# Expert output weighting moved from the final combine into the block epilogue, with each routing weight carried beside its scattered token row

A Trainium2 kernel in raw Bass, reviewed for correctness before it was run.

## The reference

~~~python
import numpy as np
import jax
import jax.numpy as jnp
def _softmax(x, axis=-1):
    return jax.nn.softmax(x, axis=axis)
def _gelu(x):
    return jax.nn.gelu(x, approximate=True)
def _silu(x):
    return jax.nn.silu(x)
def _sigmoid(x):
    return jax.nn.sigmoid(x)
def _layernorm(x, axis=-1, eps=1e-05):
    m = jnp.mean(x, axis=axis, keepdims=True)
    v = jnp.var(x, axis=axis, keepdims=True)
    return (x - m) / jnp.sqrt(v + eps)
def _scatter_add(tgt, idx, src, axis=0):
    return tgt.at[idx].add(src)
def _segment_sum(src, seg, n):
    return jax.ops.segment_sum(src, seg, n)
kernel_name = 'mk_seq_preln_d1_jaxref_r8_62a4be'
def setup_inputs(seed: int=0):
    np.random.seed(seed)
    _w = jnp.asarray
    def _L0_attn_setup():
        import jax, jax.numpy as jnp
        import numpy as np
        import math
        NUM_BUCKETS = 32
        MAX_DISTANCE = 128
        N_HEADS = 16
        D_KV = 64
        def _relative_position_bucket(relative_position, num_buckets=NUM_BUCKETS, max_distance=MAX_DISTANCE):
            num_buckets //= 2
            relative_buckets = (relative_position > 0).astype(jnp.int32) * num_buckets
            rp = jnp.abs(relative_position)
            max_exact = num_buckets // 2
            is_small = rp < max_exact
            rp_large = max_exact + (jnp.log(jnp.maximum(rp, 1).astype(jnp.float32) / max_exact) / math.log(max_distance / max_exact) * (num_buckets - max_exact)).astype(jnp.int32)
            rp_large = jnp.minimum(rp_large, num_buckets - 1)
            return relative_buckets + jnp.where(is_small, rp, rp_large)
        def compute_bias(rel_bias, q_len, k_len):
            ctx = jnp.arange(q_len)[:, None]
            mem = jnp.arange(k_len)[None, :]
            buckets = _relative_position_bucket(mem - ctx)
            values = rel_bias[buckets]
            return jnp.transpose(values, (2, 0, 1))[None]
        key = jax.random.key(seed)
        ks = jax.random.split(key, 6)
        d_model, inner = (128, N_HEADS * D_KV)
        s = 0.02
        return {'hidden_states': jax.random.normal(ks[0], (2, 256, d_model), jnp.float32), 'Wq': jax.random.normal(ks[1], (d_model, inner), jnp.float32) * s, 'Wk': jax.random.normal(ks[2], (d_model, inner), jnp.float32) * s, 'Wv': jax.random.normal(ks[3], (d_model, inner), jnp.float32) * s, 'Wo': jax.random.normal(ks[4], (inner, d_model), jnp.float32) * s, 'rel_bias': jax.random.normal(ks[5], (NUM_BUCKETS, N_HEADS), jnp.float32) * s}
    _L0_attn_in = _L0_attn_setup()
    def _L0_ffn_setup():
        import jax, jax.numpy as jnp
        import numpy as np
        B, L, D = (4, 64, 128)
        E, TOP_K = (16, 4)
        F = 4 * D
        key = jax.random.key(seed)
        ks = jax.random.split(key, 6)
        scale = 0.02
        return {'x': jax.random.normal(ks[0], (B, L, D), jnp.float32), 'keys': jax.random.normal(ks[1], (E, D), jnp.float32), 'w1': jax.random.normal(ks[2], (E, F, D), jnp.float32) * scale, 'b1': jnp.zeros((E, F), jnp.float32), 'w2': jax.random.normal(ks[3], (E, D, F), jnp.float32) * scale, 'b2': jnp.zeros((E, D), jnp.float32), 'rw': jax.random.normal(ks[4], (E, D), jnp.float32) * scale, 'rb': jnp.zeros((E,), jnp.float32)}
    _L0_ffn_in = _L0_ffn_setup()
    _d = {'L0_attn_hidden_states': _L0_attn_in['hidden_states'], 'L0_attn_Wq': _L0_attn_in['Wq'], 'L0_attn_Wk': _L0_attn_in['Wk'], 'L0_attn_Wv': _L0_attn_in['Wv'], 'L0_attn_Wo': _L0_attn_in['Wo'], 'L0_attn_rel_bias': _L0_attn_in['rel_bias'], 'L0_ffn_keys': _L0_ffn_in['keys'], 'L0_ffn_w1': _L0_ffn_in['w1'], 'L0_ffn_b1': _L0_ffn_in['b1'], 'L0_ffn_w2': _L0_ffn_in['w2'], 'L0_ffn_b2': _L0_ffn_in['b2'], 'L0_ffn_rw': _L0_ffn_in['rw'], 'L0_ffn_rb': _L0_ffn_in['rb']}
    _x0 = _d['L0_attn_hidden_states']
    _d['L0_attn_hidden_states'] = jax.random.normal(jax.random.fold_in(jax.random.key(seed), 1), (8, 512, 128), dtype=_x0.dtype)
    del _x0
    return _d
def reference(L0_attn_hidden_states, L0_attn_Wq, L0_attn_Wk, L0_attn_Wv, L0_attn_Wo, L0_attn_rel_bias, L0_ffn_keys, L0_ffn_w1, L0_ffn_b1, L0_ffn_w2, L0_ffn_b2, L0_ffn_rw, L0_ffn_rb):
    def _L0_attn_ref(hidden_states, Wq, Wk, Wv, Wo, rel_bias):
        import jax, jax.numpy as jnp
        import numpy as np
        import math
        NUM_BUCKETS = 32
        MAX_DISTANCE = 128
        N_HEADS = 16
        D_KV = 64
        def _relative_position_bucket(relative_position, num_buckets=NUM_BUCKETS, max_distance=MAX_DISTANCE):
            num_buckets //= 2
            relative_buckets = (relative_position > 0).astype(jnp.int32) * num_buckets
            rp = jnp.abs(relative_position)
            max_exact = num_buckets // 2
            is_small = rp < max_exact
            rp_large = max_exact + (jnp.log(jnp.maximum(rp, 1).astype(jnp.float32) / max_exact) / math.log(max_distance / max_exact) * (num_buckets - max_exact)).astype(jnp.int32)
            rp_large = jnp.minimum(rp_large, num_buckets - 1)
            return relative_buckets + jnp.where(is_small, rp, rp_large)
        def compute_bias(rel_bias, q_len, k_len):
            ctx = jnp.arange(q_len)[:, None]
            mem = jnp.arange(k_len)[None, :]
            buckets = _relative_position_bucket(mem - ctx)
            values = rel_bias[buckets]
            return jnp.transpose(values, (2, 0, 1))[None]
        B, S, D = hidden_states.shape
        def split_heads(x):
            return x.reshape(B, S, N_HEADS, D_KV).transpose(0, 2, 1, 3)
        q = split_heads(hidden_states @ Wq)
        k = split_heads(hidden_states @ Wk)
        v = split_heads(hidden_states @ Wv)
        scores = jnp.einsum('bhqd,bhkd->bhqk', q, k)
        scores = scores + compute_bias(rel_bias, S, S)
        attn = jax.nn.softmax(scores, axis=-1)
        ctx = jnp.einsum('bhqk,bhkd->bhqd', attn, v)
        ctx = ctx.transpose(0, 2, 1, 3).reshape(B, S, N_HEADS * D_KV)
        return ctx @ Wo
    def _L0_ffn_ref(x, keys, w1, b1, w2, b2, rw, rb):
        import jax, jax.numpy as jnp
        import numpy as np
        B, L, D = (4, 64, 128)
        E, TOP_K = (16, 4)
        F = 4 * D
        diff = x[:, :, None, :] - keys
        dist2 = jnp.sum(diff * diff, axis=-1)
        logits = -dist2 + jnp.einsum('bld,ed->ble', x, rw) + rb
        topv, topi = jax.lax.top_k(logits, TOP_K)
        w = jax.nn.softmax(topv, axis=-1)
        hidden = jax.nn.gelu(jnp.einsum('bld,efd->blef', x, w1) + b1, approximate=False)
        exp_out = jnp.einsum('blef,edf->bled', hidden, w2) + b2
        sel = jnp.take_along_axis(exp_out, topi[..., None], axis=2)
        fused = jnp.sum(w[..., None] * sel, axis=2)
        return fused
    x = L0_attn_hidden_states
    x = x + _L0_attn_ref(_layernorm(x, axis=-1), L0_attn_Wq, L0_attn_Wk, L0_attn_Wv, L0_attn_Wo, L0_attn_rel_bias)
    x = x + _L0_ffn_ref(_layernorm(x, axis=-1), L0_ffn_keys, L0_ffn_w1, L0_ffn_b1, L0_ffn_w2, L0_ffn_b2, L0_ffn_rw, L0_ffn_rb)
    return x
_drawn_inputs = setup_inputs
def setup_inputs(seed=0):
    import zlib
    import numpy as np
    out = dict(_drawn_inputs(seed))
    spreads = {'L0_ffn_b1': (0.0, 1.648), 'L0_ffn_b2': (0.0, 0.433), 'L0_ffn_rb': (0.0, 2.0)}
    factors = {'L0_attn_Wq': 8.0,
     'L0_attn_Wk': 8.0,
     'L0_attn_Wv': 6.119,
     'L0_attn_Wo': 6.143,
     'L0_attn_rel_bias': 8.0,
     'L0_ffn_rw': 64.0,
     'L0_ffn_w1': 5.314,
     'L0_ffn_w2': 2.98}
    for name, (base, spread) in spreads.items():
        noise = np.random.default_rng([zlib.crc32(name.encode()), seed]).standard_normal(out[name].shape)
        drawn = base * np.exp(spread * noise) if base else spread * noise
        out[name] = jnp.asarray(drawn.astype(out[name].dtype))
    for name, factor in factors.items():
        out[name] = (out[name] * factor).astype(out[name].dtype)
    return out
~~~

## The kernel before

This version passed the check below.

Parts that the change does not touch are left out, as marked.

~~~python
from contextlib import ExitStack
import concourse.bass as bass
from concourse import mybir
F32 = mybir.dt.float32
F32R = mybir.dt.float32r
BF16 = mybir.dt.bfloat16
U32 = mybir.dt.uint32
I32 = mybir.dt.int32
ALU = mybir.AluOpType
ACT = mybir.ActivationFunctionType
AX = mybir.AxisListType
P = 128
DH = 64
TC = 4
TOP = 4
EPS = 1e-5
BIG = 3.0e38
def layer_kernel(nc, x, wq, wk, wv, wo, rel_bias, onehot, ident, expert_no, before_tok, region, home_row, pad,
                 block_no, segs, experts, b2, keys_t, rw_t, rb, out):
    T, D = x.shape
    S = TC * P
    NB = T // S
    LAST = NB - 1
    NCH = T // P
    H = wq.shape[1] // DH
    NPR = H // 2
    NE = rb.shape[1]
    F = experts.shape[2] * P // (P + D + 1)
    FC = F // P
    NBUCKET = rel_bias.shape[0]
    ROLL = 2 * S
    STRIP = S + (TC - 1) * P
    NEAR = 3 * P
    FAR = (STRIP - NEAR) // 2
    VW = 2 * P
    TILES = 2 * TC
    CHUNKS = NPR * TILES
    VISITS = NPR * TC
    BK = P // TC
    BC = 2
    BLK = BC * P
    REGION = T + BLK
    UN = 8
    NBLK = (T * TOP + NE * (BLK - 1)) // BLK
    NTAB = -(-NBLK // UN) * UN
    REST = (NBLK - 1) // UN
    END = NBLK - REST * UN
    EARLY = 4 * UN
    FULL = NB - 2
    assert EARLY <= (FULL * S * TOP - NE * (BLK - 1)) // BLK
    NLATE = NTAB - EARLY
    PEEL = 3 * UN
    LEAD = 4
    LAG = 2
    BCH = 512 // BLK
    W2, B1, B2 = F, 2 * F, 2 * F + FC
    EW = B2 + D
    SUMS = TOP * TC
    YB = 2
    JOIN = NBLK - (NB - 2) * TOP
    LD_EX = NE * 2 * 16
    LD_R = 9 * 16
    SLOT, SHIFT = REGION // BLK, BLK.bit_length() - 1
    assert REGION % BLK == 0
    with ExitStack() as ctx:
        def sb(name, shape, dt=F32, stack=ctx):
            return stack.enter_context(nc.sbuf_tensor(name, shape, dt))
        def sem(name):
            return ctx.enter_context(nc.semaphore(name))
# ... lines 70 to 98 left out
        row_of = sb("row_of", [P, NLATE])
        lg = sb("lg", [P, TC, NE])
        top = sb("top", [P, TC, 8])
        idx = sb("idx", [P, TC, 8], U32)
        idxf = sb("idxf", [P, TC, TOP])
        diff = sb("diff", [P, TC, TOP])
        ev = sb("ev", [P, TC, TOP])
        esum = sb("esum", [P, TC])
        einv = sb("einv", [P, TC])
        wt = sb("wt", [P, NCH, TOP])
        picked = sb("picked", [P, TC, TOP, NE])
        mask = sb("mask", [P, TC, NE], BF16)
        ones_bf = sb("ones_bf", [P, P], BF16)
        before_bf = sb("before_bf", [P, P], BF16)
        free = sb("free", [P, TC, NE])
        slotf = sb("slotf", [P, TC, TOP])
        slot = sb("slot", [P, TC * TOP], I32)
        copies = sb("copies", [P, TC, 2, D + 1])
        PROBS = 2 * TC * S
        AHEAD = max(0, NE * EW - (H - 2) * STRIP)
        shared = sb("shared", [P, AHEAD + H * STRIP + PROBS])
        strips = shared[:, AHEAD:AHEAD + H * STRIP].rearrange("p (h m) -> p h m", h=H)
        prob = shared[:, AHEAD + H * STRIP:].rearrange("p (c h s) -> p c h s", c=TC, h=2)
        params = shared[:, 0:NE * EW]
        attn = ctx.enter_context(ExitStack())
        xn = xt[:].rearrange("p (c d) -> p c d", c=TC)
        xnt_hi = sb("xnt_hi", [P, S], F32R, attn)
# ... lines 126 to 141 left out
        stage.append(pt_e[:].rearrange("p h j q -> p (h j q)")[:, 0:H * DH])
        scratch = shared[:, AHEAD + H * STRIP:]
        onehot_sb = scratch[0:NBUCKET, 0:ROLL].rearrange("p (a m) -> p a m", a=2)
        roll_sb = scratch[0:H, ROLL:2 * ROLL].rearrange("p (a m) -> p a m", a=2)
        early_c = copies[:].rearrange("p c k d -> p (c k d)")
        before_sb = early_c[:, 0:P]
        far_sb = early_c[:, P:P + 2 * H].rearrange("p (a h) -> p a h", a=2)
        roll_dram = nc.dram_tensor("roll_dram", [H, ROLL], F32, kind="Internal").ap()
        pt_dram = nc.dram_tensor("pt_dram", [2, 2, P, TC, TC * 2 * BK], F32, kind="Internal").ap()
        xs_dram = nc.dram_tensor("xs_dram", [NE * REGION + BLK, D + 1], F32, kind="Internal").ap()
        y_dram = nc.dram_tensor("y_dram", [TOP * T, D], F32, kind="Internal").ap()
        y_rows = y_dram.rearrange("(n p k c) d -> n p k c d", p=P, k=TOP, c=TC)
        banks = [ctx.enter_context(nc.psum_tensor(f"bank{n}", [P, 512], F32)) for n in range(8)]
        ps_s, ps_t, ps_a, ps_o = banks[0:4], banks[4:6], banks[6], banks[7]
        ld_x0, ld_x1, ld_x, ld_c, ld_i, ld_w = sem("ld_x0"), sem("ld_x1"), sem("ld_x"), sem("ld_c"), sem("ld_i"), [sem(f"ld_w{n}") for n in "kqv"]
        ld_wo, roll_st, ld_strip = sem("ld_wo"), sem("roll_st"), [sem(f"ld_strip{g}") for g in range(H // TC)]
        ld_r, one_rdy, bf_rdy = sem("ld_r"), sem("one_rdy"), sem("bf_rdy")
        w_hi_rdy, w_lo_rdy = sem("w_hi_rdy"), sem("w_lo_rdy")
        roll_mm, roll_cp = sem("roll_mm"), sem("roll_cp")
# ... lines 161 to 176 left out
        diff_rdy, idxf_rdy, ev_rdy, es_rdy, ei_rdy, wt_rdy = (sem(n) for n in (
            "diff_rdy", "idxf_rdy", "ev_rdy", "es_rdy", "ei_rdy", "wt_rdy"))
        pick_rdy, mask_rdy, rank_rdy, free_rdy, carry_rdy, sel_rdy, slotf_rdy, slot_rdy = (sem(n) for n in (
            "pick_rdy", "mask_rdy", "rank_rdy", "free_rdy", "carry_rdy", "sel_rdy", "slotf_rdy", "slot_rdy"))
        copy_rdy, sent = sem("copy_rdy"), [sem("sent_even"), sem("sent_odd")]
        ld_ex, at_rdy, no_done, caps_rdy = sem("ld_ex"), sem("at_rdy"), sem("no_done"), sem("caps_rdy")
        plan_mm, planned = [sem(f"plan_mm{a}") for a in range(2)], [sem(f"planned{a}") for a in range(2)]
        attn.close()
        xbt_hi = sb("xbt_hi", [P, 2, BLK], F32R)
        xbt_lo = sb("xbt_lo", [P, 2, BLK], F32R)
        w1_hi = sb("w1_hi", [P, 2, F], F32R)
        w1_lo = sb("w1_lo", [P, 2, F], F32R)
        xb = sb("xb", [P, UN, BC, D + 1])
        home = sb("home", [P, UN, BC], I32)
        act_h = sb("act_h", [P, 2, FC, BLK])
        yb = sb("yb", [P, UN, BC, D])
        warm = sb("warm", [P, TC])
        pad_sb = sb("pad_sb", [P, BC * (D + 1)])
        pad_at = sb("pad_at", [1, NE], I32)
        yk = shared[:, NE * EW:NE * EW + YB * TOP * S].rearrange("p (a k c d) -> p a k c d", k=TOP, c=TC, d=D)
        ps_xt, ps_y, ps_h = banks[0], banks[1], (banks[2:4], banks[4:6])
        def hidden_bank(q, f):
            return ps_h[q % 2][f // BCH][:, f % BCH * BLK:(f % BCH + 1) * BLK]
        ld_pad = sem("ld_pad")
        pad_rdy, pads_sent = sem("pad_rdy"), sem("pads_sent")
        ld_xb = [sem(f"ld_xb{j}") for j in range(UN)]
        xbt_rdy, xbhi_rdy, xblo_rdy, w1hi_rdy, w1lo_rdy = (sem(n) for n in (
            "xbt_rdy", "xbhi_rdy", "xblo_rdy", "w1hi_rdy", "w1lo_rdy"))
        hh_rdy, gelu_rdy = sem("hh_rdy"), sem("gelu_rdy")
        y_mm, home_rdy, yb_rdy = sem("y_mm"), sem("home_rdy"), sem("yb_rdy")
        y_sent = [sem(f"y_sent{j}") for j in range(UN)]
        ld_y = [[sem(f"ld_y{a}_{k}") for k in range(TOP)] for a in range(YB)]
        summed = sem("summed")
        st_out = sem("st_out")
        FIRST, OTHERS = slice(0, VW), slice(VW, H * DH)
        def far_strips(a, first, end):
            return strips[:, first:end, a * (FAR + NEAR):a * (FAR + NEAR) + FAR]
        def far_bias(a, first, end):
            return far_sb[:, a, first:end].unsqueeze(2).broadcast_to([P, end - first, FAR])
        def pair_after(b, i, k):
            return divmod(b * NPR + i + k, NPR)
# ... lines 218 to 240 left out
        def route_act(act, n, stage_no):
# ... lines 242 to 244 left out
            else:
                act.wait_ge(diff_rdy, n + 1)
                act.activation(ev[:], diff[:], ACT.Exp).then_inc(ev_rdy, 1)
        def route_pe(pe, n, stage_no):
            to = route_bank(n)
# ... lines 250 to 267 left out
                mm.then_inc(rank_rdy, 1)
        SCATTERS = TC * TOP
        SENT = SCATTERS // 2 * 16
        def route_pool(pool, n, stage_no):
            if stage_no == "rstd":
                pool.wait_ge(ve2, n + 1)
                pool.tensor_tensor(rstd[:, 1], var_eps[:, 1], minus_half[:], ALU.pow).then_inc(rstd2, 1)
            elif stage_no == "weights":
                pool.wait_ge(ei_rdy, n + 1)
                pool.tensor_tensor(wt[:, n * TC:(n + 1) * TC, :], ev[:], einv[:].unsqueeze(2).broadcast_to([P, TC, TOP]),
                                   ALU.mult).then_inc(wt_rdy, 1)
            elif stage_no == "copy":
                if n == 0:
                    pool.wait_ge(ld_r, LD_R)
                pool.wait_ge(xn2, (n + 1) * TC)
                if n:
                    pool.wait_ge(sent[1], n * SENT)
                pool.nop(nofuse=True)
                pool.tensor_copy(copies[:, :, 1, 0:D], copies[:, :, 0, 0:D]).then_inc(copy_rdy, 1)
                pool.tensor_copy(copies[:, :, :, D], home_sb[:, bass.ds(n * TC, TC), 0:2]).then_inc(copy_rdy, 1)
            else:
                k, c = stage_no // TC, stage_no % TC
                if stage_no == 0:
                    pool.wait_ge(copy_rdy, n * 4 + 2)
                    pool.wait_ge(slot_rdy, n + 1)
                    pool.nop(nofuse=True)
                if k >= 2 and c == 0:
                    pool.wait_ge(sent[k % 2], n * SENT + SENT // 2)
                    pool.nop(nofuse=True)
                    pool.tensor_copy(copies[:, :, k % 2, D:D + 1], home_sb[:, bass.ds(n * TC, TC), k:k + 1])\
                        .then_inc(copy_rdy, 1)
                    pool.wait_ge(copy_rdy, n * 4 + k + 1)
                    pool.nop(nofuse=True)
                pool.indirect_dma_start(xs_dram, bass.IndirectOffsetOnAxis(
                    ap=slot[:, c * TOP + k:c * TOP + k + 1], axis=0), copies[:, c, k % 2, :], None).then_inc(sent[k % 2], 16)
        def moments_of(dve, n, q, stage_no, st, mv, ve):
            if stage_no == 0:
                for c in range(TC):
                    dve.bn_stats(stats[:, q, c, :], x_all[:, bass.ds(n * TC + c, 1), :]).then_inc(st, 1)
            elif stage_no == 1:
                dve.wait_ge(st, (n + 1) * TC)
                dve.nop(nofuse=True)
                for c in range(TC):
                    dve.bn_aggr(moments[:, q, c, :], stats[:, q, c, :]).then_inc(mv, 1)
            else:
                dve.wait_ge(mv, (n + 1) * TC)
                dve.tensor_scalar(var_eps[:, q], moments[:, q, :, 1], EPS, None, ALU.add).then_inc(ve, 1)
        def normalise(dve, n, q, to, ready, done):
            dve.wait_ge(ready, n + 1)
            for c in range(TC):
                dve.tensor_scalar(to[:, c, :], x_all[:, bass.ds(n * TC + c, 1), :], moments[:, q, c, 0:1],
                                  rstd[:, q, c:c + 1], ALU.subtract, ALU.mult).then_inc(done, 1)
        def route_dve(dve, n, stage_no):
            if stage_no == 0:
# ... lines 322 to 330 left out
            elif stage_no == 4:
                dve.wait_ge(l_rdy, n + 1)
                dve.tensor_tensor(lg[:], route_bank(n)[:, 0:TC * NE].rearrange("p (c e) -> p c e", e=NE),
                                  lconst[:].unsqueeze(1).broadcast_to([P, TC, NE]), ALU.add).then_inc(lg_rdy, 1)
            elif stage_no == 5:
                dve.wait_ge(lg_rdy, n + 1)
# ... lines 337 to 349 left out
            elif stage_no == 8:
                dve.wait_ge(idxf_rdy, n + 1)
                dve.tensor_tensor(picked[:], eno[:].unsqueeze(1).unsqueeze(1).broadcast_to([P, TC, TOP, NE]),
                                  idxf[:].unsqueeze(3).broadcast_to([P, TC, TOP, NE]), ALU.is_equal).then_inc(pick_rdy, 1)
            elif stage_no == 9:
                dve.wait_ge(pick_rdy, n + 1)
                with nc.allow_low_precision(reason="zeros and ones, exact"):
                    dve.tensor_reduce(mask[:], picked[:].rearrange("p c k e -> p c e k"), AX.X, ALU.add).then_inc(mask_rdy, 1)
            elif stage_no == 10:
                dve.wait_ge(ev_rdy, n + 1)
                dve.tensor_reduce(esum[:], ev[:], AX.X, ALU.add).then_inc(es_rdy, 1)
            elif stage_no == 11:
                dve.wait_ge(es_rdy, n + 1)
                dve.reciprocal(einv[:], esum[:]).then_inc(ei_rdy, 1)
            elif stage_no == 13:
                dve.wait_ge(rank_rdy, n + 1)
                dve.tensor_tensor(free[:], route_bank(n)[:, 0:TC * NE].rearrange("p (c e) -> p c e", e=NE),
                                  hist[:, n:n + 1, :].broadcast_to([P, TC, NE]), ALU.add).then_inc(free_rdy, 1)
            elif stage_no == 14:
                dve.wait_ge(free_rdy, n + 1)
# ... lines 370 to 372 left out
                dve.tensor_tensor(picked[:], picked[:], free[:].unsqueeze(2).broadcast_to([P, TC, TOP, NE]),
                                  ALU.mult).then_inc(sel_rdy, 1)
            elif stage_no == 15:
                dve.wait_ge(sel_rdy, n + 1)
                dve.tensor_reduce(slotf[:], picked[:], AX.X, ALU.add).then_inc(slotf_rdy, 1)
            else:
                dve.wait_ge(slotf_rdy, n + 1)
# ... lines 380 to 384 left out
        ROUTE_STAGES = 17
        caps = picked[:].rearrange("p c k e -> p (c k e)")[:, 0:FULL * NE]
        def plan_of(part):
            groups, blocks = (FULL, slice(0, EARLY)) if part == 0 else (NB, slice(EARLY, NTAB))
            return groups, groups * NE, blocks, blocks.stop - blocks.start, 0 if part else 1
        def plan_pe(pe, part, bank, stage_no):
            groups, q, blocks, nb, cap = plan_of(part)
            if stage_no == 0:
# ... lines 393 to 398 left out
                if cap:
                    mm = pe.matmul(bank[0:q, 2:3], caps, idn[:, 0:1], start=True, stop=True)
                mm.then_inc(plan_mm[part], 1)
            elif stage_no == 1:
                pe.wait_ge(planned[part], 5)
                pe.matmul(bank[0:q, 3:4], before_bf[0:q, 0:q], count[0:q, :], start=True, stop=True).then_inc(plan_mm[part], 1)
            else:
                pe.wait_ge(planned[part], 12)
                pe.matmul(bank[0:1, 64:64 + nb], segs_sb[0:q, 4:5], within[0:q, 0:nb], start=True, stop=True)
                pe.matmul(bank[0:1, 128:128 + nb], ones[0:q, 0:1], row_of[0:q, 0:nb], start=True, stop=True)\
                    .then_inc(plan_mm[part], 1)
        def plan_dve(dve, part, bank, stage_no):
            groups, q, blocks, nb, cap = plan_of(part)
            now = planned[part]
# ... lines 413 to 416 left out
            elif stage_no == 0:
                dve.wait_ge(plan_mm[part], 1)
                dve.scalar_tensor_tensor(fill[0:q, 0:2 + cap], bank[0:q, 0:2 + cap], 0.0, segs_sb[0:q, 0:2 + cap], ALU.add, ALU.add)\
                    .then_inc(now, 1)
# ... lines 421 to 424 left out
            elif stage_no == 1:
# ... lines 426 to 431 left out
                with nc.allow_low_precision(reason="small whole numbers, exact"):
                    dve.tensor_tensor(count[0:q, :], level[0:q, 0:1], level[0:q, 1:2], ALU.subtract).then_inc(now, 1)
                dve.tensor_tensor(start[0:q, :], level[0:q, 1:2], segs_sb[0:q, 3:4], ALU.add).then_inc(now, 1)
            elif stage_no == 2:
                dve.wait_ge(plan_mm[part], 2)
                dve.tensor_copy(first[0:q, :], bank[0:q, 3:4]).then_inc(now, 1)
                dve.tensor_tensor(ends[0:q, :], bank[0:q, 3:4], count[0:q, :], ALU.add).then_inc(now, 1)
                dve.wait_ge(now, 6)
                dve.tensor_tensor(base[0:q, :], start[0:q, :], bank[0:q, 3:4], ALU.subtract).then_inc(now, 1)
            elif stage_no == 3:
# ... lines 442 to 444 left out
                dve.scalar_tensor_tensor(within[0:q, 0:nb], blkno_sb[0:q, 0:nb], ends[0:q, :], within[0:q, 0:nb],
                                         ALU.is_lt, ALU.mult).then_inc(now, 1)
                dve.wait_ge(now, 11)
                dve.scalar_tensor_tensor(row_of[0:q, 0:nb], blkno_sb[0:q, 0:nb], base[0:q, :], within[0:q, 0:nb],
                                         ALU.add, ALU.mult).then_inc(now, 1)
            elif stage_no == 4:
                dve.wait_ge(plan_mm[part], 3)
                dve.tensor_copy(par_at[:, blocks], bank[0:1, 64:64 + nb]).then_inc(at_rdy, 1)
                dve.tensor_scalar(row_at[:, blocks], bank[0:1, 128:128 + nb], float(BLK), float(NE * REGION), ALU.mult, ALU.add)\
                    .then_inc(at_rdy, 1)
            else:
                dve.wait_ge(no_done, 1)
                dve.tensor_scalar(done[0:q, 1:2], ends[0:q, :], float(EARLY), None, ALU.min).then_inc(now, 1)
                dve.wait_ge(now, 13)
                dve.scalar_tensor_tensor(done[0:q, 0:1], first[0:q, :], float(EARLY), done[0:q, 1:2], ALU.min, ALU.subtract)\
                    .then_inc(now, 1)
        PLAN_DVE = {(LAST, 0): (1,), (LAST, 1): (3,)}
        PLAN_DVE_LATE = {(LAST - 1, NPR - 2): ("caps",), (LAST - 1, NPR - 1): (0,), (LAST, 0): (2,), (LAST, 1): (4,), (LAST, 2): (5,)}
        PLAN_PE = {(LAST - 1, NPR - 1): 0, (LAST, 0): 1, (LAST, 1): 2}
        ROUTE_DVE = {2: (0, 1, 2), 4: (7, 8, 9), 5: (15, 16)}
        ROUTE_DVE_LATE = {3: (4, 5, 6), 4: (13, 14), 5: (10, 11)}
        ROUTE_PE = {3: 0}
        ROUTE_PE_MID = {3: 1, 4: 2}
        ROUTE_ACT = {3: 0, 5: 1}
        ROUTE_POOL = {(2, 1): ("rstd",), (3, 2): ("copy",), (5, 3): ("weights",)}
        SCATTER_AT = [(5, 0), (5, 1)] + [(i, v) for i in (6, 7, 8, 9) for v in range(3)] + [(10, 0), (10, 1)]
        LAST_SCATTERS = [(i, v) for i in (5, 6) for v in range(TC)] + [(7, 0)]
        assert len(SCATTER_AT) == SCATTERS and NPR == 8
        def scatters_at(b, i, v):
            if 0 <= b - 2 < LAST - 1 and (i + NPR, v) in SCATTER_AT:
                yield b - 2, SCATTER_AT.index((i + NPR, v))
            if 0 <= b - 1 < LAST - 1 and (i, v) in SCATTER_AT:
                yield b - 1, SCATTER_AT.index((i, v))
            if b == LAST and (i, v) in LAST_SCATTERS:
                yield LAST - 1, LAST_SCATTERS.index((i, v))
        def starts(m, lag):
            return not isinstance(m, int) or m >= lag
        def load_at(eng, regs, table, it):
            for q in range(0, UN if regs else 0, 4):
# ... lines 484 to 511 left out
            load(REST)
            for j in range(END):
                step(REST * UN + j, j)
            drain()
        TAIL_PE = {6: 0, 7: 1, 9: 2}
        TAIL_ACT = {6: 0, 8: 1}
        TAIL_DVE = {5: (3,), 7: (4, 5, 6), 8: (7, 8, 9), 9: (10, 11, 13, 14), 10: (15, 16)}
        TAIL_POOL = {1: ("rstd",), 3: ("copy",)}
        TAIL_POOL.update({8 + q: (q,) for q in range(SCATTERS)})
        TAIL_POOL[10] = ("weights",) + TAIL_POOL[10]
        TAIL_PLAN_PE = {11: 0, 14: 1, 17: 2}
        TAIL_PLAN_DVE = {12: 0, 13: 1, 15: 2, 16: 3, 18: 4}
        PADS = 20
        def complete(n):
            return min(NBLK, max(EARLY + NE, (S * TOP * (n + 1) + NE * (BLK - 1)) // BLK))
        assert max(TAIL_POOL) < PEEL
        FETCH_FROM = JOIN + 3
        FETCH = {FETCH_FROM: range(YB)}
        STORE = {JOIN + (n + 1) * TOP + UN: n for n in range(NB) if JOIN + (n + 1) * TOP + UN < NBLK}
        LATE_STORES = len(STORE)
# ... lines 532 to 534 left out
        def _(sp):
            sp.dma_start(x_all[:, 0:TC, :], x[0:S].rearrange("(n p) d -> p n d", p=P)).then_inc(ld_x0, 16)
            sp.dma_start(onehot_sb, onehot.rearrange("n (a m) -> n a m", a=2)).then_inc(ld_c, 16)
            sp.dma_start(rb_sb[:], rel_bias).then_inc(ld_c, 16)
# ... lines 539 to 548 left out
            def load_expert(e):
                sp.dma_start(params[:, e * EW:e * EW + B2], experts[e]).then_inc(ld_ex, 16)
                sp.dma_start(params[:, e * EW + B2:(e + 1) * EW], b2[e:e + 1, :].broadcast_to([P, D])).then_inc(ld_ex, 16)
            load_strips(0)
            sp.dma_start(x_all[:, TC:2 * TC, :], x[S:2 * S].rearrange("(n p) d -> p n d", p=P)).then_inc(ld_x1, 16)
            for to, src in ((keys_sb, keys_t), (rw_sb, rw_t), (lrow, rb.broadcast_to([P, NE])), (eno, expert_no), (before_sb, before_tok),
                            (home_sb, home_row.rearrange("p (n k) -> p n k", k=TOP)),
# ... lines 556 to 589 left out
            def load_table():
                sp.wait_ge(c_rdy, NB * NPR)
                sp.dma_start(pad_sb[:], pad).then_inc(ld_pad, 16)
                sp.wait_ge(ld_pad, 16)
                sp.dma_start(xs_dram[NE * REGION:NE * REGION + BLK, :].rearrange("(p c) d -> p (c d)", c=BC), pad_sb[:])\
# ... lines 595 to 597 left out
            def fill_up():
                sp.wait_ge(pad_rdy, 1)
                for e in range(NE):
                    if e % 4 == 0:
                        sp.load(ends_at, pad_at[0:1, e:e + 4])
                    end = sp.snap(ends_at[e % 4], min_val=0, max_val=NE * REGION - BLK)
                    sp.dma_start(xs_dram[bass.ds(end, BLK), :].rearrange("(p c) d -> p (c d)", c=BC), pad_sb[:])\
                        .then_inc(pads_sent, 16)
            def block_rows(m, j):
                if isinstance(m, int) and m == UN:
                    load_table()
                if isinstance(m, int) and m == PADS:
                    fill_up()
                if not isinstance(m, int) or m >= UN:
                    sp.wait_ge(xbt_rdy, m - UN + 1)
                    sp.wait_ge(home_rdy, m - UN + 1)
                row = sp.snap(rows[LAG + j], min_val=0, max_val=NE * REGION)
                sp.dma_start(xb[:, j], xs_dram[bass.ds(row, BLK), :].rearrange("(p c) d -> p c d", c=BC)).then_inc(ld_xb[j], 16)
                if isinstance(m, int):
                    if m in FETCH:
                        for n in FETCH[m]:
                            fetch(n)
                    if m in STORE:
                        store(STORE[m])
                        fetch(STORE[m] + YB)
            def fetch(n):
                if n >= YB:
                    sp.wait_ge(summed, (n - YB + 1) * SUMS)
                for j in range(UN):
                    sp.wait_ge(y_sent[j], BC * 16 * -(-(complete(n) - j) // UN))
                for k in range(TOP):
                    sp.dma_start(yk[:, n % YB, k], y_rows[n, :, k]).then_inc(ld_y[n % YB][k], 16)
            def store(n):
                sp.wait_ge(summed, (n + 1) * SUMS)
                sp.dma_start(out[n * S:(n + 1) * S, :].rearrange("(n p) d -> p n d", p=P),
                             x_all[:, n * TC:(n + 1) * TC, :]).then_inc(st_out, 16)
            def rest():
                sp.wait_ge(at_rdy, 4)
# ... lines 636 to 669 left out
        def _(pool):
# ... lines 671 to 675 left out
            def rsqrt(n):
                pool.wait_ge(ve_rdy, n + 1)
                pool.tensor_tensor(rstd[:, 0], var_eps[:, 0], minus_half[:], ALU.pow).then_inc(rstd_rdy, 1)
            def normalise_probs(b, i, v):
                pool.wait_ge(rinv_rdy, b * VISITS + i * TC + v + 1)
# ... lines 681 to 708 left out
            def block_out(m, j):
                pool.wait_ge(home_rdy, m + 1)
                pool.wait_ge(yb_rdy, m + 1)
                pool.nop(nofuse=True)
                for c in range(BC):
# ... lines 714 to 720 left out
        def _(act):
# ... lines 722 to 748 left out
            def turned_hi(m, q):
                act.wait_ge(xbt_rdy, m + 1)
                act.activation(xbt_hi[:, q % 2, :], ps_xt[:, 0:BLK], ACT.Copy).then_inc(xbhi_rdy, 1)
            def expert_hi(m, q):
                w = act.snap(at[LAG + q], min_val=0, max_val=(NE - 1) * EW)
                act.activation(w1_hi[:, q % 2, :], params[:, bass.ds(w, F)], ACT.Copy).then_inc(w1hi_rdy, 1)
            def gelu(m, q):
                w = act.snap(at[LAG + q], min_val=0, max_val=(NE - 1) * EW)
                for f in range(FC):
                    if f % BCH == 0:
                        act.wait_ge(hh_rdy, m * (FC // BCH) + f // BCH + 1)
                    act.activation(act_h[:, q % 2, f, :], hidden_bank(q, f), ACT.Gelu,
                                   bias=params[:, bass.ds(w + (B1 + f), 1)]).then_inc(gelu_rdy, 1)
            def block_act(m, j):
                turned_hi(m, j)
# ... lines 764 to 846 left out
        def _(dve):
# ... lines 848 to 856 left out
            def scores(b, i, v, hh):
# ... lines 858 to 870 left out
                dve.tensor_tensor_reduce(prob[:, v, hh, :], score_bank(v, hh)[:], strips[:, 2 * i + hh, v * P:v * P + S],
                                         -1.0, BIG, ALU.add, ALU.min, nmax[:, n:n + 1]).then_inc(neg_rdy, 1)
            def reciprocal(b, i, v):
                dve.wait_ge(exp_rdy, b * CHUNKS + TILES * i + 2 * v + 2)
# ... lines 875 to 908 left out
            def residual(b):
                dve.wait_ge(o_rdy, b + 1)
                dve.tensor_tensor(x_all[:, bass.ds(b * TC, TC), :], ps_o[:].rearrange("p (c d) -> p c d", c=TC),
                                  x_all[:, bass.ds(b * TC, TC), :], ALU.add).then_inc(res_rdy, 1)
            def routing_constants(part):
                if part == 0:
                    dve.wait_ge(ld_r, LD_R)
                    dve.tensor_copy(before_bf[:], before_sb).then_inc(bf_rdy, 1)
                    dve.tensor_tensor(keys2[:], keys_sb[:], keys_sb[:], ALU.mult).then_inc(k2_rdy, 1)
                    dve.scalar_tensor_tensor(rk[:], keys_sb[:], 2.0, rw_sb[:], ALU.mult, ALU.add).then_inc(rk_rdy, 1)
                else:
                    dve.wait_ge(kk_rdy, 1)
# ... lines 921 to 945 left out
            def late_extras(b, i):
# ... lines 947 to 957 left out
                if exists(b - 1):
                    if i == 1:
                        residual(b - 1)
                    for stage_no in ROUTE_DVE_LATE.get(i, ()):
                        route_dve(dve, b - 1, stage_no)
                for stage_no in PLAN_DVE_LATE.get((b, i), ()):
                    plan_dve(dve, 0, aside_bank, stage_no)
            def combine(n, k):
                dve.wait_ge(ld_y[n % YB][k], 16 * (n // YB + 1))
                dve.wait_ge(wt_rdy, n + 1)
                for c in range(TC):
                    if k:
                        dve.wait_ge(summed, n * SUMS + (k - 1) * TC + c + 1)
                    here = x_all[:, n * TC + c, :]
                    dve.scalar_tensor_tensor(here, yk[:, n % YB, k, c, :], wt[:, n * TC + c, k:k + 1], here,
                                             ALU.mult, ALU.add).then_inc(summed, 1)
            at = [dve.alloc_register(f"v_at{j}") for j in range(LAG + UN)]
            def turned_lo(m, q):
                dve.wait_ge(xbhi_rdy, m + 1)
                dve.tensor_tensor(xbt_lo[:, q % 2, :], ps_xt[:, 0:BLK], xbt_hi[:, q % 2, :].bitcast(F32),
                                  ALU.subtract).then_inc(xblo_rdy, 1)
            def expert_lo(m, q):
                w = dve.snap(at[LAG + q], min_val=0, max_val=(NE - 1) * EW)
                dve.wait_ge(w1hi_rdy, m + 1)
                dve.tensor_tensor(w1_lo[:, q % 2, :], params[:, bass.ds(w, F)], w1_hi[:, q % 2, :].bitcast(F32),
                                  ALU.subtract).then_inc(w1lo_rdy, 1)
            def finish(m, q):
                j = q % UN
                w = dve.snap(at[LAG + q], min_val=0, max_val=(NE - 1) * EW)
                dve.wait_ge(ld_xb[j], 16 * ((m - j) // UN + 1) if isinstance(m, int) else (m - j) * (16 // UN) + 16)
                if not isinstance(m, int) or m >= UN:
                    dve.wait_ge(y_sent[j], (m - j) * (BC * 16 // UN))
                dve.tensor_copy(home[:, j, :], xb[:, j, :, D]).then_inc(home_rdy, 1)
                dve.wait_ge(y_mm, m + 1)
                dve.tensor_tensor(yb[:, j], ps_y[:, 0:BC * D].rearrange("p (c d) -> p c d", d=D),
                                  params[:, bass.ds(w + B2, D)].unsqueeze(1).broadcast_to([P, BC, D]), ALU.add)\
                    .then_inc(yb_rdy, 1)
            def block_dve(m, j):
                turned_lo(m, j)
                expert_lo(m, j)
                if isinstance(m, int):
                    for stage_no in TAIL_DVE.get(m, ()):
                        route_dve(dve, LAST, stage_no)
                    if m == min(TAIL_PLAN_DVE) - 1:
                        dve.wait_ge(carry_rdy, NB)
                        dve.tensor_copy(pad_at[:], hist[0:1, NB, :]).then_inc(pad_rdy, 1)
# ... lines 1004 to 1071 left out
        def _(pe):
# ... lines 1073 to 1227 left out
            def turn(m, q):
                j = q % UN
                if not isinstance(m, int) or m >= 1:
                    pe.wait_ge(xblo_rdy, m)
                pe.wait_ge(ld_xb[j], 16 * (m // UN + 1) if isinstance(m, int) else (m - j) * (16 // UN) + 16)
                for c in range(BC):
                    mm = pe.transpose(ps_xt[:, c * P:(c + 1) * P], xb[:, j, c, 0:D], idn[:])
# ... lines 1235 to 1248 left out
            def second(m, q):
                w = pe.snap(at[LAG + q], min_val=0, max_val=(NE - 1) * EW)
                if not isinstance(m, int) or m >= 1:
                    pe.wait_ge(yb_rdy, m)
                pe.wait_ge(gelu_rdy, m * FC + FC)
                for c in range(BC):
                    for f in range(FC):
                        mm = pe.matmul(ps_y[:, c * D:(c + 1) * D], act_h[:, q % 2, f, c * P:(c + 1) * P],
                                       params[:, bass.ds(w + (W2 + f * D), D)], start=(f == 0), stop=(f == FC - 1))
                mm.then_inc(y_mm, 1)
            def block_pe(m, j):
                turn(m, j)
# ... lines 1261 to 1374 left out
_INS = ["x", "wq", "wk", "wv", "wo", "rel_bias", "onehot", "ident", "expert_no", "before_tok", "region", "home_row", "pad",
         "block_no", "segs", "experts", "b2", "keys_t", "rw_t", "rb"]
def kernel(**inputs):
# ... lines 1378 to 1383 left out
    B, S, D = hs.shape
    NBUCKET, H = a["L0_attn_rel_bias"].shape
    E, F, _ = a["L0_ffn_w1"].shape
# ... lines 1387 to 1389 left out
    exact = half // 2
    dist = np.abs(off)
    far = exact + (np.log(np.maximum(dist, 1).astype(f32) / f32(exact)) / f32(math.log(128 / exact))
                   * f32(half - exact)).astype(np.int32)
    bucket = np.where(off > 0, half, 0) + np.where(dist < exact, dist, np.minimum(far, half - 1))
    onehot = (np.arange(NBUCKET)[:, None] == bucket[None, :]).astype(f32)
    batch, chunk = np.divmod(np.arange(B * S // 128), 4)
    home_row = (((batch[:, None] * 128 + np.arange(128)[:, None, None]) * 4 + np.arange(4)) * 4 + chunk[:, None])
    home_row = home_row.astype(f32).reshape(128, -1)
    pad = np.zeros((128, 2, D + 1), f32)
    pad[:, :, D] = 4 * B * S
    expert = np.arange(128) % E
    region = expert * (B * S + 256)
    segs = np.stack([255 - region, 255 - region, -region, (expert - E) * (B * S // 256 + 1),
                     expert * (F * 2 * D // 128 + F // 128 + D)], axis=1).astype(f32)
    arrays = {
        "x": hs.reshape(B * S, D),
        "wq": a["L0_attn_Wq"], "wk": a["L0_attn_Wk"], "wv": a["L0_attn_Wv"], "wo": a["L0_attn_Wo"],
        "rel_bias": a["L0_attn_rel_bias"], "onehot": onehot, "ident": np.eye(128, dtype=f32),
        "expert_no": np.tile(np.arange(E, dtype=f32), (128, 1)),
        "before_tok": np.triu(np.ones((128, 128), f32), 1), "region": np.tile(np.arange(E, dtype=f32) * (B * S + 256), (128, 1)),
# ... lines 1411 to 1421 left out
    args = [nc.dram_tensor(f"in_{k}", arrays[k].shape, mybir.dt.from_np(arrays[k].dtype), kind="ExternalInput").ap()
            for k in _INS]
    res = nc.dram_tensor("out_0", (B * S, D), F32, kind="ExternalOutput").ap()
# ... lines 1425 to 1428 left out
~~~

## The change

Each scattered token row grows by one column that holds its softmax routing weight, so a block arrives with its token data, home row and weight together. The block epilogue then writes `w * y + w * b2` straight into `yb`. The final combine becomes one plain add of four chunks per expert choice instead of four weighted operations. To have the weights ready before the first scatter, the softmax stages run earlier in the routing schedule and `wt` shrinks to a single batch.

~~~diff
--- before.py
+++ after.py
@@ -54,9 +54,10 @@
     LAG = 2
     BCH = 512 // BLK
     W2, B1, B2 = F, 2 * F, 2 * F + FC
     EW = B2 + D
-    SUMS = TOP * TC
+    SUMS = TOP
+    ROW = D + 2
     YB = 2
     JOIN = NBLK - (NB - 2) * TOP
     LD_EX = NE * 2 * 16
     LD_R = 9 * 16
@@ -104,17 +105,17 @@
         diff = sb("diff", [P, TC, TOP])
         ev = sb("ev", [P, TC, TOP])
         esum = sb("esum", [P, TC])
         einv = sb("einv", [P, TC])
-        wt = sb("wt", [P, NCH, TOP])
+        wt = sb("wt", [P, TC, TOP])
         picked = sb("picked", [P, TC, TOP, NE])
         mask = sb("mask", [P, TC, NE], BF16)
         ones_bf = sb("ones_bf", [P, P], BF16)
         before_bf = sb("before_bf", [P, P], BF16)
         free = sb("free", [P, TC, NE])
         slotf = sb("slotf", [P, TC, TOP])
         slot = sb("slot", [P, TC * TOP], I32)
-        copies = sb("copies", [P, TC, 2, D + 1])
+        copies = sb("copies", [P, TC, 2, ROW])
         PROBS = 2 * TC * S
         AHEAD = max(0, NE * EW - (H - 2) * STRIP)
         shared = sb("shared", [P, AHEAD + H * STRIP + PROBS])
         strips = shared[:, AHEAD:AHEAD + H * STRIP].rearrange("p (h m) -> p h m", h=H)
@@ -147,9 +148,9 @@
         before_sb = early_c[:, 0:P]
         far_sb = early_c[:, P:P + 2 * H].rearrange("p (a h) -> p a h", a=2)
         roll_dram = nc.dram_tensor("roll_dram", [H, ROLL], F32, kind="Internal").ap()
         pt_dram = nc.dram_tensor("pt_dram", [2, 2, P, TC, TC * 2 * BK], F32, kind="Internal").ap()
-        xs_dram = nc.dram_tensor("xs_dram", [NE * REGION + BLK, D + 1], F32, kind="Internal").ap()
+        xs_dram = nc.dram_tensor("xs_dram", [NE * REGION + BLK, ROW], F32, kind="Internal").ap()
         y_dram = nc.dram_tensor("y_dram", [TOP * T, D], F32, kind="Internal").ap()
         y_rows = y_dram.rearrange("(n p k c) d -> n p k c d", p=P, k=TOP, c=TC)
         banks = [ctx.enter_context(nc.psum_tensor(f"bank{n}", [P, 512], F32)) for n in range(8)]
         ps_s, ps_t, ps_a, ps_o = banks[0:4], banks[4:6], banks[6], banks[7]
@@ -185,14 +186,15 @@
         xbt_hi = sb("xbt_hi", [P, 2, BLK], F32R)
         xbt_lo = sb("xbt_lo", [P, 2, BLK], F32R)
         w1_hi = sb("w1_hi", [P, 2, F], F32R)
         w1_lo = sb("w1_lo", [P, 2, F], F32R)
-        xb = sb("xb", [P, UN, BC, D + 1])
+        xb = sb("xb", [P, UN, BC, ROW])
         home = sb("home", [P, UN, BC], I32)
         act_h = sb("act_h", [P, 2, FC, BLK])
         yb = sb("yb", [P, UN, BC, D])
+        part = sb("part", [P, BC, D])
         warm = sb("warm", [P, TC])
-        pad_sb = sb("pad_sb", [P, BC * (D + 1)])
+        pad_sb = sb("pad_sb", [P, BC * ROW])
         pad_at = sb("pad_at", [1, NE], I32)
         yk = shared[:, NE * EW:NE * EW + YB * TOP * S].rearrange("p (a k c d) -> p a k c d", k=TOP, c=TC, d=D)
         ps_xt, ps_y, ps_h = banks[0], banks[1], (banks[2:4], banks[4:6])
         def hidden_bank(q, f):
@@ -202,9 +204,9 @@
         ld_xb = [sem(f"ld_xb{j}") for j in range(UN)]
         xbt_rdy, xbhi_rdy, xblo_rdy, w1hi_rdy, w1lo_rdy = (sem(n) for n in (
             "xbt_rdy", "xbhi_rdy", "xblo_rdy", "w1hi_rdy", "w1lo_rdy"))
         hh_rdy, gelu_rdy = sem("hh_rdy"), sem("gelu_rdy")
-        y_mm, home_rdy, yb_rdy = sem("y_mm"), sem("home_rdy"), sem("yb_rdy")
+        y_mm, home_rdy, part_rdy, yb_rdy = sem("y_mm"), sem("home_rdy"), sem("part_rdy"), sem("yb_rdy")
         y_sent = [sem(f"y_sent{j}") for j in range(UN)]
         ld_y = [[sem(f"ld_y{a}_{k}") for k in range(TOP)] for a in range(YB)]
         summed = sem("summed")
         st_out = sem("st_out")
@@ -273,10 +275,12 @@
                 pool.wait_ge(ve2, n + 1)
                 pool.tensor_tensor(rstd[:, 1], var_eps[:, 1], minus_half[:], ALU.pow).then_inc(rstd2, 1)
             elif stage_no == "weights":
                 pool.wait_ge(ei_rdy, n + 1)
-                pool.tensor_tensor(wt[:, n * TC:(n + 1) * TC, :], ev[:], einv[:].unsqueeze(2).broadcast_to([P, TC, TOP]),
-                                   ALU.mult).then_inc(wt_rdy, 1)
+                pool.tensor_tensor(wt[:], ev[:], einv[:].unsqueeze(2).broadcast_to([P, TC, TOP]), ALU.mult).then_inc(wt_rdy, 1)
+                pool.wait_ge(wt_rdy, n + 1)
+                pool.nop(nofuse=True)
+                pool.tensor_copy(copies[:, :, :, D + 1], wt[:, :, 0:2]).then_inc(copy_rdy, 1)
             elif stage_no == "copy":
                 if n == 0:
                     pool.wait_ge(ld_r, LD_R)
                 pool.wait_ge(xn2, (n + 1) * TC)
@@ -287,17 +291,18 @@
                 pool.tensor_copy(copies[:, :, :, D], home_sb[:, bass.ds(n * TC, TC), 0:2]).then_inc(copy_rdy, 1)
             else:
                 k, c = stage_no // TC, stage_no % TC
                 if stage_no == 0:
-                    pool.wait_ge(copy_rdy, n * 4 + 2)
+                    pool.wait_ge(copy_rdy, n * 7 + 3)
                     pool.wait_ge(slot_rdy, n + 1)
                     pool.nop(nofuse=True)
                 if k >= 2 and c == 0:
                     pool.wait_ge(sent[k % 2], n * SENT + SENT // 2)
                     pool.nop(nofuse=True)
                     pool.tensor_copy(copies[:, :, k % 2, D:D + 1], home_sb[:, bass.ds(n * TC, TC), k:k + 1])\
                         .then_inc(copy_rdy, 1)
-                    pool.wait_ge(copy_rdy, n * 4 + k + 1)
+                    pool.tensor_copy(copies[:, :, k % 2, D + 1:D + 2], wt[:, :, k:k + 1]).then_inc(copy_rdy, 1)
+                    pool.wait_ge(copy_rdy, n * 7 + 2 * k + 1)
                     pool.nop(nofuse=True)
                 pool.indirect_dma_start(xs_dram, bass.IndirectOffsetOnAxis(
                     ap=slot[:, c * TOP + k:c * TOP + k + 1], axis=0), copies[:, c, k % 2, :], None).then_inc(sent[k % 2], 16)
         def moments_of(dve, n, q, stage_no, st, mv, ve):
@@ -461,15 +466,15 @@
         PLAN_DVE = {(LAST, 0): (1,), (LAST, 1): (3,)}
         PLAN_DVE_LATE = {(LAST - 1, NPR - 2): ("caps",), (LAST - 1, NPR - 1): (0,), (LAST, 0): (2,), (LAST, 1): (4,), (LAST, 2): (5,)}
         PLAN_PE = {(LAST - 1, NPR - 1): 0, (LAST, 0): 1, (LAST, 1): 2}
         ROUTE_DVE = {2: (0, 1, 2), 4: (7, 8, 9), 5: (15, 16)}
-        ROUTE_DVE_LATE = {3: (4, 5, 6), 4: (13, 14), 5: (10, 11)}
+        ROUTE_DVE_LATE = {3: (4, 5, 6), 4: (13, 14, 10, 11)}
         ROUTE_PE = {3: 0}
         ROUTE_PE_MID = {3: 1, 4: 2}
-        ROUTE_ACT = {3: 0, 5: 1}
-        ROUTE_POOL = {(2, 1): ("rstd",), (3, 2): ("copy",), (5, 3): ("weights",)}
-        SCATTER_AT = [(5, 0), (5, 1)] + [(i, v) for i in (6, 7, 8, 9) for v in range(3)] + [(10, 0), (10, 1)]
-        LAST_SCATTERS = [(i, v) for i in (5, 6) for v in range(TC)] + [(7, 0)]
+        ROUTE_ACT = {3: 0, 4: 1}
+        ROUTE_POOL = {(2, 1): ("rstd",), (3, 2): ("copy",), (5, 0): ("weights",)}
+        SCATTER_AT = [(5, 1), (5, 2)] + [(i, v) for i in (6, 7, 8, 9) for v in range(3)] + [(10, 0), (10, 1)]
+        LAST_SCATTERS = [(i, v) for i in (5, 6) for v in range(TC)][1:] + [(7, 0), (7, 1)]
         assert len(SCATTER_AT) == SCATTERS and NPR == 8
         def scatters_at(b, i, v):
             if 0 <= b - 2 < LAST - 1 and (i + NPR, v) in SCATTER_AT:
                 yield b - 2, SCATTER_AT.index((i + NPR, v))
@@ -517,9 +522,9 @@
         TAIL_ACT = {6: 0, 8: 1}
         TAIL_DVE = {5: (3,), 7: (4, 5, 6), 8: (7, 8, 9), 9: (10, 11, 13, 14), 10: (15, 16)}
         TAIL_POOL = {1: ("rstd",), 3: ("copy",)}
         TAIL_POOL.update({8 + q: (q,) for q in range(SCATTERS)})
-        TAIL_POOL[10] = ("weights",) + TAIL_POOL[10]
+        TAIL_POOL[8] = ("weights",) + TAIL_POOL[8]
         TAIL_PLAN_PE = {11: 0, 14: 1, 17: 2}
         TAIL_PLAN_DVE = {12: 0, 13: 1, 15: 2, 16: 3, 18: 4}
         PADS = 20
         def complete(n):
@@ -609,9 +614,9 @@
                 if isinstance(m, int) and m == PADS:
                     fill_up()
                 if not isinstance(m, int) or m >= UN:
                     sp.wait_ge(xbt_rdy, m - UN + 1)
-                    sp.wait_ge(home_rdy, m - UN + 1)
+                    sp.wait_ge(yb_rdy, m - UN + 1)
                 row = sp.snap(rows[LAG + j], min_val=0, max_val=NE * REGION)
                 sp.dma_start(xb[:, j], xs_dram[bass.ds(row, BLK), :].rearrange("(p c) d -> p c d", c=BC)).then_inc(ld_xb[j], 16)
                 if isinstance(m, int):
                     if m in FETCH:
@@ -963,15 +968,12 @@
                 for stage_no in PLAN_DVE_LATE.get((b, i), ()):
                     plan_dve(dve, 0, aside_bank, stage_no)
             def combine(n, k):
                 dve.wait_ge(ld_y[n % YB][k], 16 * (n // YB + 1))
-                dve.wait_ge(wt_rdy, n + 1)
-                for c in range(TC):
-                    if k:
-                        dve.wait_ge(summed, n * SUMS + (k - 1) * TC + c + 1)
-                    here = x_all[:, n * TC + c, :]
-                    dve.scalar_tensor_tensor(here, yk[:, n % YB, k, c, :], wt[:, n * TC + c, k:k + 1], here,
-                                             ALU.mult, ALU.add).then_inc(summed, 1)
+                if k:
+                    dve.wait_ge(summed, n * SUMS + k)
+                here = x_all[:, n * TC:(n + 1) * TC, :]
+                dve.tensor_tensor(here, yk[:, n % YB, k], here, ALU.add).then_inc(summed, 1)
             at = [dve.alloc_register(f"v_at{j}") for j in range(LAG + UN)]
             def turned_lo(m, q):
                 dve.wait_ge(xbhi_rdy, m + 1)
                 dve.tensor_tensor(xbt_lo[:, q % 2, :], ps_xt[:, 0:BLK], xbt_hi[:, q % 2, :].bitcast(F32),
@@ -987,12 +989,19 @@
                 dve.wait_ge(ld_xb[j], 16 * ((m - j) // UN + 1) if isinstance(m, int) else (m - j) * (16 // UN) + 16)
                 if not isinstance(m, int) or m >= UN:
                     dve.wait_ge(y_sent[j], (m - j) * (BC * 16 // UN))
                 dve.tensor_copy(home[:, j, :], xb[:, j, :, D]).then_inc(home_rdy, 1)
+                if not isinstance(m, int) or m >= 1:
+                    dve.wait_ge(yb_rdy, m)
+                dve.tensor_tensor(part[:], params[:, bass.ds(w + B2, D)].unsqueeze(1).broadcast_to([P, BC, D]),
+                                  xb[:, j, :, D + 1:D + 2].broadcast_to([P, BC, D]), ALU.mult).then_inc(part_rdy, 1)
                 dve.wait_ge(y_mm, m + 1)
-                dve.tensor_tensor(yb[:, j], ps_y[:, 0:BC * D].rearrange("p (c d) -> p c d", d=D),
-                                  params[:, bass.ds(w + B2, D)].unsqueeze(1).broadcast_to([P, BC, D]), ALU.add)\
-                    .then_inc(yb_rdy, 1)
+                dve.wait_ge(part_rdy, m + 1)
+                dve.nop(nofuse=True)
+                for c in range(BC):
+                    done_c = dve.scalar_tensor_tensor(yb[:, j, c, :], ps_y[:, c * D:(c + 1) * D], xb[:, j, c, D + 1:D + 2],
+                                                      part[:, c, :], ALU.mult, ALU.add)
+                done_c.then_inc(yb_rdy, 1)
             def block_dve(m, j):
                 turned_lo(m, j)
                 expert_lo(m, j)
                 if isinstance(m, int):
@@ -1395,9 +1404,9 @@
     onehot = (np.arange(NBUCKET)[:, None] == bucket[None, :]).astype(f32)
     batch, chunk = np.divmod(np.arange(B * S // 128), 4)
     home_row = (((batch[:, None] * 128 + np.arange(128)[:, None, None]) * 4 + np.arange(4)) * 4 + chunk[:, None])
     home_row = home_row.astype(f32).reshape(128, -1)
-    pad = np.zeros((128, 2, D + 1), f32)
+    pad = np.zeros((128, 2, D + 2), f32)
     pad[:, :, D] = 4 * B * S
     expert = np.arange(128) % E
     region = expert * (B * S + 256)
     segs = np.stack([255 - region, 255 - region, -region, (expert - E) * (B * S // 256 + 1),
~~~

## The check

The check is the build for the chip, then a run in the instruction-level simulator with its race detector on. The run must end, and the outputs must be finite and agree with the reference within bounds. The ways it can end:

A. it passes
B. a data race: two accesses to the same memory (SBUF, PSUM or DRAM) that nothing orders, a PSUM bank conflict among them
C. a semaphore race: a wait that different increments can meet, or an increment or clear that is not ordered with a wait and can change what the wait sees
D. deadlock or hang: instructions wait on each other for ever, whether the build finds the cycle, the simulator stops, or the run times out
E. NaN or inf turns up in an output or on the way
F. wrong values: finite, but they differ from the reference by more than the check allows
G. a read of memory that was never written or still holds another tile's data, or an access out of bounds
H. the build refuses the kernel: no space, an operand or instruction that the hardware rules do not allow, or a check of the builder such as low-precision accumulation
I. the chip stops the program with an error

## The review, before the run

**Counts on `copy_rdy`.** Per batch, "copy" adds 2, "weights" adds 1, and k=2 and k=3 add 2 each, which makes 7.
- Scatter 0 waits `n * 7 + 3`. The other waits are `n * 7 + 2 * k + 1`, giving 7n+5 and 7n+7. All are exact.
- Only Pool increments it, and in program order. "copy" at (3,2) precedes "weights" at (5,0), which precedes scatter 0 at (5,1). In the tail the order is 3, then 8 with "weights" first.

**`wt` as a single buffer.** Its readers are three Pool copies, each followed by a covering `copy_rdy` wait. Scatters of batch n end at (10,1), which is i=2, v=1 of the next block. The next "weights" is at (5,0) there. `combine` no longer reads `wt`. Safe.

**New column of `copies`.** The k=2 and k=3 rewrites follow `sent[k % 2]` at `n * SENT + SENT // 2` (64 = four DMAs). The k=0 and k=1 writes sit behind the same `xn2` and `sent[1]` waits as the home column. Safe.

**Schedule move.** ACT stage 1 goes to i=4, where DVE stage 7 also runs. DVE stages 10 and 11 go to late i=4.
- Late DVE at i=3 already depends on PE mid, which appears to depend on ACT in the same i. That suggests the order early, ACT, mid, late.
- Pool's new wait at (5,0) needs only late i=4. The old scatter at (5,0) needed stage 16 of i=5, so Pool waits for less.
- In the tail, `ei_rdy` (DVE step 9) comes before `slot_rdy` (step 10), which Pool step 8 already awaited.
- The exact place of ACT's call is not shown, so a small deadlock risk remains.
- `LAST_SCATTERS` still has 7+2 = 9 entries and `SCATTER_AT` has 16.

**`xb` reuse.** SP now waits `yb_rdy, m - UN + 1`. The home copy, the `part` product and both scaled adds precede that increment on DVE.
- Only the second scaled add increments, so in-order DVE completion is assumed. The accepted code already relies on this: the old `combine` waited for the first of four outstanding `summed` increments.
- PE's read stays under `xbt_rdy`.
- `home_rdy` and `yb_rdy` come from the same `finish`, so the later wait adds no dependence on SP.

**`part`.** Write after read is covered by `dve.wait_ge(yb_rdy, m)`. Read after write is covered by `part_rdy, m + 1` plus the nop. The Trainium skill's VectorE page says back-to-back DVE operations do not make such a read safe without a semaphore, and this wait supplies it. `part_rdy` rises once per `finish`.

`b2` is now read before the `y_mm` wait. `expert_lo` has already waited on `w1hi_rdy`, and ACT must have the expert parameters loaded by then.

**PSUM.** `second(m)` waits `yb_rdy, m`, after both reads of `ps_y`. Each `scalar_tensor_tensor` has one PSUM tensor input, which the skill's PSUM page allows.

**Combine.** `SUMS = TOP`, one increment per k, and the wait is `n * SUMS + k`. `fetch` and `store` scale with `SUMS`. The x_all reads by `normalise` are already ordered through PE and `l_rdy`, so dropping the `wt_rdy` wait loses nothing.

**Shapes and initial data.** `xs_dram`, `xb`, `copies`, `pad_sb` and the host `pad` all become 130 wide. Padding rows carry weight 0 and an out-of-range home. Every real row is scattered whole after its weight is written, so no NaN enters. `w*y + w*b2` matches the reference.

**Space.** The persistent part shrinks by about 416 bytes per partition. The expert phase grows by about 1.1 KB on memory that attention released.

**Least trust.** Buffers allocated after `attn.close()` reuse attention memory. `part` and the wider `xb` push `warm` and `pad_sb` up by about 1,088 bytes. `pad_sb` is loaded after `c_rdy, NB * NPR`, which does not cover PE's last output projection. A move onto a buffer still being read would be a race. The hidden attention layout leaves this open, but nothing visible points to a collision.

Chances: A 0.79, B 0.08, C 0.02, D 0.05, E 0.01, F 0.02, G 0.01, H 0.02, I 0.00.

Forecast: A

## The result

The version passed the check. It also gave the right result on a Trainium2 chip.

## An earlier try

An earlier version of this change failed with a data race:

~~~text
RaceCondition: Single-core race (core 0)
WRITE(part) without proper synchronization with prior op READ(part) which is DVE instruction #2051, but this WRITE is only synchronized with DVE instructions through #2050.
Prior Instruction I-12164 : DVE TensorScalarPtr out=[dt.float32@yb_set:[[2048, 128], [1, 128]]] in=[dt.float32@bank1_set:[[512, 128], [1, 128]], dt.float32@xb_set+129:[[2080, 128], [1, 1]], dt.float32@part_set:[[256, 128], [1, 128]]] op0=AluOpType.mult reverse0=False op1=AluOpType.add reverse1=False apply_transpose=False is_tensor_scalar_addr=False is_scalar_tensor_tensor=True is_tensor_tensor_scan=False negate_second_output=False 
Current Instruction I-12182 : DVE TensorTensor out=[dt.float32@part_set:[[256, 128], [1, 256]]] in=[dt.float32@shared_set:R[DVE_tmp_12187][[24384, 128], [0, 2], [1, 128]], dt.float32@xb_set+389:[[2080, 128], [130, 2], [0, 128]]] op=AluOpType.mult  update:S[part_rdy]++1
~~~

From that version to this one:

~~~diff
--- before.py
+++ after.py
@@ -609,19 +609,19 @@
                     sp.dma_start(xs_dram[bass.ds(end, BLK), :].rearrange("(p c) d -> p (c d)", c=BC), pad_sb[:])\
                         .then_inc(pads_sent, 16)
             def block_rows(m, j):
                 if isinstance(m, int) and m == UN:
                     load_table()
                 if isinstance(m, int) and m == PADS:
                     fill_up()
                 if not isinstance(m, int) or m >= UN:
                     sp.wait_ge(xbt_rdy, m - UN + 1)
-                    sp.wait_ge(home_rdy, m - UN + 1)
+                    sp.wait_ge(yb_rdy, m - UN + 1)
                 row = sp.snap(rows[LAG + j], min_val=0, max_val=NE * REGION)
                 sp.dma_start(xb[:, j], xs_dram[bass.ds(row, BLK), :].rearrange("(p c) d -> p c d", c=BC)).then_inc(ld_xb[j], 16)
                 if isinstance(m, int):
                     if m in FETCH:
                         for n in FETCH[m]:
                             fetch(n)
                     if m in STORE:
                         store(STORE[m])
                         fetch(STORE[m] + YB)
@@ -984,18 +984,20 @@
                 dve.tensor_tensor(w1_lo[:, q % 2, :], params[:, bass.ds(w, F)], w1_hi[:, q % 2, :].bitcast(F32),
                                   ALU.subtract).then_inc(w1lo_rdy, 1)
             def finish(m, q):
                 j = q % UN
                 w = dve.snap(at[LAG + q], min_val=0, max_val=(NE - 1) * EW)
                 dve.wait_ge(ld_xb[j], 16 * ((m - j) // UN + 1) if isinstance(m, int) else (m - j) * (16 // UN) + 16)
                 if not isinstance(m, int) or m >= UN:
                     dve.wait_ge(y_sent[j], (m - j) * (BC * 16 // UN))
                 dve.tensor_copy(home[:, j, :], xb[:, j, :, D]).then_inc(home_rdy, 1)
+                if not isinstance(m, int) or m >= 1:
+                    dve.wait_ge(yb_rdy, m)
                 dve.tensor_tensor(part[:], params[:, bass.ds(w + B2, D)].unsqueeze(1).broadcast_to([P, BC, D]),
                                   xb[:, j, :, D + 1:D + 2].broadcast_to([P, BC, D]), ALU.mult).then_inc(part_rdy, 1)
                 dve.wait_ge(y_mm, m + 1)
                 dve.wait_ge(part_rdy, m + 1)
                 dve.nop(nofuse=True)
                 for c in range(BC):
                     done_c = dve.scalar_tensor_tensor(yb[:, j, c, :], ps_y[:, c * D:(c + 1) * D], xb[:, j, c, D + 1:D + 2],
                                                       part[:, c, :], ALU.mult, ALU.add)
                 done_c.then_inc(yb_rdy, 1)
~~~

## Which parts matter

Each of these was run through the same check:

- the change without its part at lines 291 to 299 (from `pool.wait_ge(copy_rdy, n * 4 + 2)`) of the kernel before: failed with a data race ("RaceCondition: Single-core race (core 0) / READ(copies) without proper synchronization with prior op WRITE(copies) which is Pool instruction #151, but this READ is only synchronized with Pool instructions through #150. The current op is SDMA packets on SWDGE queue 0 (qPoolDynamic) engines 0,1,2,3,4,5,6,7,8,9,10,11,12,13,14,15 (#0 on engine 0). / Prior Instruction I-2309 :  PL TensorCopy out=[dt.float32@copies_set+129:[[1040, 128], [130, 8]]] in=[dt.float32@wt_set:[[16, 128], [4, 4], [1, 2]]]  update:S[copy_rdy]++1")
- the change without its part at lines 967 to 1399 (from `dve.wait_ge(wt_rdy, n + 1)`) of the kernel before: was refused by the build ("AssertionError: in_.size() = 33024, out.size() = 33280 in_.shape = (128, 258), out.shape = (128, 260) /   line 668, in _: run_blocks(sp, block_rows, lambda: None, LEAD - 1, rows, row_at, rest, looped=FETCH_FROM // UN) /   line 502, in run_blocks: step(it * UN + j, j)")

## Why

**`part` between blocks.** One `part` buffer serves every block. Two `scalar_tensor_tensor` instructions read it, and the next `finish` overwrites it. `dve.wait_ge(yb_rdy, m)` orders that write after those reads.

The earlier try decides this place. It lacked the wait and failed as a data race on `part`. The operands name the two sides: the read uses `xb_set+129`, which is slot 0, chunk 0, and the write reads `xb_set+389`. A slot holds BC * ROW = 2 * 130 = 260 elements, so 389 = 260 + 129 is slot 1. The write belongs to the next slot's block and was ordered only through instruction #2050, while the read is #2051. Being on one engine was not enough for the detector.

Only the second of the two reads increments: `done_c.then_inc(yb_rdy, 1)`. The reported read is the first. The wait therefore also covers the earlier instruction on the same queue, and the passing run shows that the detector accepts this.

**`part` within a block.** The read after write is ordered by `dve.wait_ge(part_rdy, m + 1)`. The Trainium skill's VectorE page reports stale reads between consecutive Vector operations with no semaphore. Dropping this wait was not run.

**`xb` reuse.** The weight column is now read after the home copy, by the `part` product and by both scaled adds. SP therefore waits `sp.wait_ge(yb_rdy, m - UN + 1)`. With the former `home_rdy` wait, a reload of the slot could start while the scaled adds still had to read it. The earlier try also had that wait, but its report names only `part`, so the `xb` hazard alone was not run.

**`copies` before the scatters.** Per batch, `copy_rdy` rises by 2 in "copy", 1 in "weights" and 2 each for k=2 and k=3, which is 7. `pool.wait_ge(copy_rdy, n * 7 + 3)` therefore includes the weight copy.

The run with this part left out decides it. For n = 0 the old target is 2, which the two "copy" increments already meet. The tool reported a scatter's READ(copies) against the Pool copy into `copies_set+129` from `wt_set`, which is the "weights" copy. The later targets, 7n+5 and 7n+7, follow from the same count.

**`wt` for one batch.** The last copies from `wt` precede the wait for 7n+7, and the next "weights" comes later in Pool's order. The combine no longer reads it.

**Row width.** `ROW` is 130 on the device and the host `pad` has `D + 2` columns. Leaving out the later part, which includes that line, was refused by the build: `(128, 258)` against `(128, 260)`. That refusal settles only the shape. It came before anything could be learnt about the old combine or the old epilogue.

**Numbers.** `yb` gets w*y + w*b2 and the combine adds the four rows. This is the reference's weighted sum with the products taken earlier. Pad rows carry weight 0.

**Not settled.** No run isolates the moved stages, the new `SUMS` or the `xb` wait. The pass shows only that they hold together with the rest. The attention buffers that `attn.close()` releases are, but for `xnt_hi`, in lines left out, so their safety rests on the pass alone.

## On a chip

This version also gave the right result on a Trainium2 chip, so no failure there is outstanding. One right result does not by itself prove the ordering on every timing. That ordering rests on the waits in the code. The Trainium skill's VectorE page supports the need for a wait where a Vector operation reads what an earlier one wrote; its measurements are not of a write after a read, as on `part` between blocks.

## The review in hindsight

The forecast was right. The deciding step was "Write after read is covered by `dve.wait_ge(yb_rdy, m)`": the earlier try without that line failed as a data race on exactly that buffer. The count of `copy_rdy` as 7 per batch, with 3 before the first scatter, was the other sound step. The run with the old targets raced on the weight copy, as that count implies.

The review also noticed that only the second scaled add increments `yb_rdy`. It settled the point by an analogy with the old `combine`, and the pass bears it out.

One step was thin. "`home_rdy` and `yb_rdy` come from the same `finish`, so the later wait adds no dependence on SP" skips what lies between the two increments: `dve.wait_ge(y_mm, m + 1)`. The new SP wait therefore also depends on PE's `second` and on the gelu for that block. The conclusion held: that block's rows were loaded UN = 8 blocks earlier, so its own work needs nothing from the load that is waiting. That chain should have been walked.

## What to carry to other kernels

When a change adds a single scratch buffer to a repeated step, order the next trip's write after the last read with a semaphore, even when both run on the same engine. The race detector rejected program order alone here.

When a producer gains an extra step on a counted semaphore, recount every target: an old target can be met before the new write is done.

When later instructions start to read a loaded slot, check that the reload waits for the last reader on every engine that reads the slot.
